# A change to a kernel

A Trainium2 kernel in Tile for eight cores. Each change is traced through the code before it is run; then its result is given, and at the end why.

## The inputs

From the reference program:

~~~python
kernel_name = 'mk_adaln_d1_jaxref_r8_b2aa2c'
~~~

The reference program's inputs, by name, type and shape, before any split over the cores:

~~~text
L0_attn_x: bfloat16 [32, 256, 128]
L0_attn_W_qkv: bfloat16 [3072, 128]
L0_attn_b_qkv: bfloat16 [3072]
L0_attn_W_o: bfloat16 [128, 1024]
L0_attn_b_o: bfloat16 [128]
L0_ffn_gate_weight: bfloat16 [32, 128]
L0_ffn_gate_bias: bfloat16 [32]
L0_ffn_w_gate: bfloat16 [32, 128, 64]
L0_ffn_w_up: bfloat16 [32, 128, 64]
L0_ffn_w_down: bfloat16 [32, 64, 128]
L0_ffn_shared_w_gate: bfloat16 [128, 64]
L0_ffn_shared_w_up: bfloat16 [128, 64]
L0_ffn_shared_w_down: bfloat16 [64, 128]
L0_ffn_anchor_w_gate: bfloat16 [16, 128, 32]
L0_ffn_anchor_w_up: bfloat16 [16, 128, 32]
L0_ffn_anchor_w_down: bfloat16 [16, 32, 128]
L0_c: bfloat16 [32, 128]
L0_wmod: bfloat16 [128, 768]
~~~

## The kernel

This version passes the check below.

~~~python
from contextlib import ExitStack
from concourse import mybir
from concourse.kernels.custom_comms.mesh import tile_mesh_allgather_device
F32 = mybir.dt.float32
BF16 = mybir.dt.bfloat16
ACT = mybir.ActivationFunctionType
ALU = mybir.AluOpType
AX = mybir.AxisListType
NEG = -1.0e30
def input_shard_spec():
    ax = ("core_a", "core_b", "hbm")
    return {"L0_attn_x": (ax, None, None), "L0_c": (ax, None)}
def kernel(tc, ins, outs):
    nc = tc.nc
    x, out = ins["L0_attn_x"], outs[0]
    rg = [list(range(8))]
    V, A, G = nc.vector, nc.scalar, nc.gpsimd
    def mm(o, lhsT, rhs, start, stop):
        nc.tensor.matmul(o, lhsT=lhsT, rhs=rhs, start=start, stop=stop, skip_group_check=True)
    es = ExitStack()
    with es:
        cp = es.enter_context(tc.sbuf_pool(name="const", bufs=1))
        wk = es.enter_context(tc.sbuf_pool(name="work", bufs=2))
        pt = es.enter_context(tc.sbuf_pool(name="pt", bufs=4))
        def ct(shape, dt, name):
            return cp.tile(shape, dt, name=name)
        X = ct([128, 8, 128], BF16, "X")
        xv = x.rearrange("b (p k) d -> p b (k d)", k=2)
        Xv = X[:].rearrange("p (b k) d -> p b (k d)", k=2)
        c4 = ct([4, 128], BF16, "c4")
        nc.scalar.dma_start(out=c4[:], in_=ins["L0_c"][:, :])
        A.preload_act_table_set("natural_log_exp_and_others")
        nc.sync.dma_start(out=Xv[:, 0], in_=xv[:, 0])
        wmod = ct([128, 768], BF16, "wmod")
        nc.sync.dma_start(out=wmod[:], in_=ins["L0_wmod"][:, :])
        Wn = ct([128, 8, 384], BF16, "Wn")
        wsrc = ins["L0_attn_W_qkv"].rearrange("(j p c) D -> p j (c D)", p=128, c=3)
        nc.scalar.dma_start(out=Wn[:, 0:4], in_=wsrc[:, 0:4])
        nc.sync.dma_start(out=Xv[:, 1], in_=xv[:, 1])
        b8 = ct([8, 384], BF16, "b8")
        nc.sync.dma_start(out=b8[:], in_=ins["L0_attn_b_qkv"].rearrange("(j e) -> j e", j=8))
        nc.sync.dma_start(out=Wn[:, 4:8], in_=wsrc[:, 4:8])
        cwB = ct([128, 20, 1024], BF16, "cwB")
        brow = cwB[0:1, 0:3].rearrange("o a b -> o (a b)")
        nc.sync.dma_start(out=brow, in_=ins["L0_attn_b_qkv"].rearrange("(o e) -> o e", o=1))
        nc.sync.dma_start(out=Xv[:, 2:4], in_=xv[:, 2:4])
        Won = ct([128, 1024], BF16, "Won")
        nc.sync.dma_start(out=Won[:], in_=ins["L0_attn_W_o"][:, :])
        borow = ct([1, 128], BF16, "borow")
        nc.sync.dma_start(out=borow[:], in_=ins["L0_attn_b_o"].rearrange("(o e) -> o e", o=1))
        gwn = ct([32, 128], BF16, "gwn")
        nc.sync.dma_start(out=gwn[:], in_=ins["L0_ffn_gate_weight"][:, :])
        gb16 = ct([128, 32], BF16, "gb16")
        nc.sync.dma_start(
            out=gb16[:],
            in_=ins["L0_ffn_gate_bias"].rearrange("(o e) -> o e", o=1).to_broadcast([128, 32]),
        )
        ones = ct([128, 128], BF16, "ones")
        V.memset(ones[:], 1.0)
        ident = ct([128, 128], BF16, "ident")
        G.memset(ident[:], 1.0)
        G.affine_select(
            out=ident[:], in_=ident[:], pattern=[[1, 128]], compare_op=ALU.is_equal,
            fill=0.0, base=0, channel_multiplier=-1,
        )
        eps1 = ct([128, 1], F32, "eps1")
        V.memset(eps1[:], 1e-5)
        eps2 = ct([128, 1], F32, "eps2")
        V.memset(eps2[:], 1.1920929e-07)
        mhalf = ct([128, 4], F32, "mhalf")
        V.memset(mhalf[:], -0.5)
        maskM = ct([128, 4, 128], BF16, "maskM")
        G.memset(maskM[:], 0.0)
        G.affine_select(
            out=maskM[:], in_=maskM[:], pattern=[[0, 4], [1, 128]], compare_op=ALU.is_ge,
            fill=NEG, base=0, channel_multiplier=-1,
        )
        WqT = ct([128, 8, 128], BF16, "WqT")
        WkT = ct([128, 8, 128], BF16, "WkT")
        WvT = ct([128, 8, 128], BF16, "WvT")
        wvf = WvT[:].rearrange("p a b -> p (a b)")
        WoTb = ct([128, 4, 8, 128], BF16, "WoTb")
        bcol = ct([128, 8], BF16, "bcol")
        bv = ct([128, 1024], BF16, "bv")
        G.memset(bv[:], 0.0)
        sel = ct([128, 128], BF16, "sel")
        V.memset(sel[:], 0.0)
        V.memset(sel[0:1, :], 1.0)
        mod = ct([128, 6, 4], F32, "mod")
        gaB = ct([128, 4, 128], BF16, "gaB")
        bob = ct([1, 4, 128], BF16, "bob")
        dgb = ct([128, 4, 128], BF16, "dgb")
        gwT = ct([128, 32], BF16, "gwT")
        nT = ct([128, 1024], BF16, "nT")
        qes = ExitStack()
        qkp = qes.enter_context(tc.sbuf_pool(name="qkp", bufs=1))
        qT = qkp.tile([128, 8, 1024], BF16, name="qT")
        kT = qkp.tile([128, 8, 1024], BF16, name="kT")
        X1 = ct([128, 8, 128], F32, "X1")
        h2T = ct([128, 1024], BF16, "h2T")
        cwT = ct([48, 1024], BF16, "cwT")
        outS = ct([128, 8, 128], BF16, "outS")
        cwd = nc.dram_tensor("cwd", [48, 1024], BF16)
        wg = ct([128, 42 * 64], BF16, "wg")
        wu = ct([128, 42 * 64], BF16, "wu")
        wd = ct([128, 21, 128], BF16, "wd")
        mps = es.enter_context(tc.psum_pool(name="mps", bufs=2))
        mcur = [mps]
        es2 = ExitStack()
        vps = es2.enter_context(tc.psum_pool(name="vps", bufs=1))
        def mtile(shape, dt, name="m"):
            return mcur[0].tile(shape, dt, name=name, tag="m")
        def rsqrt_act(o, i, scale, eps):
            A.activation(o, i, ACT.Ln, bias=eps, scale=scale)
            A.activation(o, o, ACT.Exp, scale=-0.5)
        scT = ct([128, 2, 4], BF16, "scT")
        def warm(n):
            ps = vps.tile([128, 4, 128], F32, name="vp")
            for _ in range(n):
                mm(ps[:], ones[:], ones[:].unsqueeze(1).to_broadcast([128, 4, 128]), True, True)
        def mod_a():
            cps = mtile([128, 4], BF16)
            nc.tensor.transpose(cps[:], c4[:], ident[0:4, 0:4])
            sg = wk.tile([128, 4], F32, name="sg")
            A.activation(sg[:], cps[:], ACT.Exp, scale=-1.0)
            V.tensor_scalar(sg[:], sg[:], 1.0, None, ALU.add)
            V.reciprocal(sg[:], sg[:])
            scf = wk.tile([128, 4], F32, name="scf")
            V.tensor_tensor(scf[:], sg[:], cps[:], ALU.mult)
            V.tensor_copy(scT[:, 0], scf[:])
            V.tensor_tensor(scT[:, 1], scf[:], scT[:, 0], ALU.subtract)
        def mod_b():
            mp = mtile([128, 6, 4], F32)
            for j in range(6):
                for v in range(2):
                    mm(mp[:, j], wmod[:, j * 128:(j + 1) * 128], scT[:, v], j == 0 and v == 0, v == 1)
            V.tensor_copy(mod[:], mp[:])
            cv = mod[:].rearrange("p (a c) b -> p a c b", a=2)[:, :, 1]
            V.tensor_scalar(cv, cv, 1.0, None, ALU.add)
        def gates():
            gv = mod[:].rearrange("p (a c) b -> p a c b", a=2)[:, :, 2]
            gc = ct([128, 2, 4], F32, "gc")
            sgn = ct([128, 2, 4], F32, "sgn")
            V.tensor_scalar(sgn[:], gv, 0.0, 2.0, ALU.is_ge, ALU.mult)
            V.tensor_scalar(sgn[:], sgn[:], -1.0, None, ALU.add)
            V.tensor_tensor(gc[:], gv, sgn[:], ALU.mult)
            V.scalar_tensor_tensor(gc[:], gc[:], 0.25, sgn[:], ALU.max, ALU.mult)
            dga = ct([128, 4, 128], BF16, "dga")
            for b in range(4):
                G.tensor_scalar(dga[:, b], ident[:], gc[:, 0, b:b + 1], 1.0, ALU.mult, ALU.mult)
            yield
            yield
            yield 2
            gp = mtile([128, 4, 128], F32)
            mm(gp[:], ones[:], dga[:], True, True)
            A.copy(gaB[:], gp[:])
            for b in range(4):
                G.tensor_scalar(dgb[:, b], ident[:], gc[:, 1, b:b + 1], 1.0, ALU.mult, ALU.mult)
            yield 2
            tp = mtile([128, 8, 128], BF16)
            for j in range(8):
                nc.tensor.transpose(tp[:, j], Won[:, j * 128:(j + 1) * 128], ident[:])
            woT = ct([128, 8, 128], BF16, "woT")
            A.copy(woT[:], tp[:])
            yield
            for b in range(4):
                G.tensor_tensor(WoTb[:, b], woT[:],
                                gaB[:, b].unsqueeze(1).to_broadcast([128, 8, 128]), ALU.mult)
                G.tensor_tensor(bob[:, b], borow[:], gaB[0:1, b], ALU.mult)
            tp = mtile([128, 32], BF16)
            nc.tensor.transpose(tp[:], gwn[:], ident[0:32, 0:32])
            V.tensor_copy(gwT[:], tp[:])
        def ln1(b):
            late = b >= 2
            st = wk.tile([128, 2, 6], F32, name="st")
            mv = wk.tile([128, 2, 2], F32, name="mv")
            for k in range(2):
                V.bn_stats(st[:, k], X[:, 2 * b + k])
            for k in range(2):
                V.bn_aggr(mv[:, k], st[:, k])
            rs = wk.tile([128, 2], F32, name="rs")
            if late:
                yield
                G.tensor_scalar(rs[:], mv[:, :, 1], 1e-5, 1.0, ALU.add, ALU.mult)
                G.tensor_tensor(rs[:], rs[:], mhalf[:, 0:2], ALU.pow)
            else:
                rsqrt_act(rs[:], mv[:, :, 1], 1.0, eps1[:])
            yield
            xh = wk.tile([128, 2, 128], BF16, name="xh")
            for k in range(2):
                (G if late else V).tensor_scalar(xh[:, k], X[:, 2 * b + k], mv[:, k, 0:1], rs[:, k:k + 1],
                                                 ALU.subtract, ALU.mult)
            yield
            if late:
                yield
            tp = mtile([128, 2, 128], BF16)
            for k in range(2):
                nc.tensor.transpose(tp[:, k], xh[:, k], ident[:])
            hT = wk.tile([128, 256], BF16, name="hT")
            hq = wk.tile([128, 256], BF16, name="hq")
            V.tensor_scalar(hT[:], tp[:].rearrange("p k t -> p (k t)"), mod[:, 1, b:b + 1], mod[:, 0, b:b + 1],
                            ALU.mult, ALU.add)
            (G if late else V).tensor_tensor(hq[:], hT[:], hT[:], ALU.mult)
            yield 2
            sq = mtile([128, 256], F32)
            mm(sq[:], ones[:], hq[:], True, True)
            rr = wk.tile([128, 256], F32, name="rr")
            rsqrt_act(rr[:], sq[:], 1.0 / 128, eps2[:])
            (G if late else V).tensor_tensor(
                nT[:, b * 256:b * 256 + 256].rearrange("f (p k) -> f k p", k=2),
                hT[:].rearrange("f (k p) -> f k p", k=2), rr[:].rearrange("f (k p) -> f k p", k=2), ALU.mult)
        def w_prep(c, W, g, eng):
            tp = mtile([128, 4, 128], BF16)
            for j in range(4):
                nc.tensor.transpose(tp[:, j], Wn[:, 4 * g + j, c * 128:(c + 1) * 128], ident[:])
            dst = W[:, 4 * g:4 * g + 4]
            if eng is A:
                A.copy(dst, tp[:])
            else:
                eng.tensor_copy(dst, tp[:])
        def bias_prep():
            tp = mtile([128, 8], BF16)
            nc.tensor.transpose(tp[:], b8[:].rearrange("j (p c) -> j c p", c=3)[:, 1], ident[0:8, 0:8])
            V.tensor_copy(bcol[:], tp[:])
        def wv_prep(g):
            tp = mtile([128, 4, 128], BF16)
            for j in range(4):
                nc.tensor.transpose(tp[:, j], Wn[:, 4 * g + j, 256:384], ident[:])
            wv = wvf.rearrange("p (g par j d) -> p g par j d", g=2, par=2, j=4)
            tv = tp[:].rearrange("p j (par d) -> p par j d", par=2)
            V.tensor_copy(wv[:, g], tv)
            bsrc = brow.rearrange("o (g j par d c) -> o g c par j d", g=2, j=4, par=2, c=3)
            bdst = bv[0:1, :].rearrange("o (g par j d) -> o g par j d", g=2, par=2, j=4)
            G.tensor_copy(bdst[:, g], bsrc[:, g, 2])
        def qk(b, jj, c):
            tsl = slice(b * 256, b * 256 + 256)
            W, dst = ((WqT, qT), (WkT, kT))[c]
            ps = mtile([128, 2, 256], F32)
            for i in range(2):
                mm(ps[:, i], W[:, 2 * jj + i], nT[:, tsl], True, True)
            d = dst[:, 2 * jj:2 * jj + 2, tsl]
            if c == 0:
                A.copy(d, ps[:])
            else:
                V.tensor_tensor(d, ps[:], bcol[:, 2 * jj:2 * jj + 2].unsqueeze(2).to_broadcast([128, 2, 256]),
                                ALU.add)
        units = [(b, g, par) for b in range(4) for g in range(2) for par in range(2)]
        st_ = {}
        def scores(u, half):
            b, g, par = units[u]
            P = slice(par * 64, par * 64 + 64)
            t0 = b * 256
            d = st_.setdefault(u, {})
            if half == 0:
                sp = d["sA"] = spA.tile([128, 2, 4, 128], F32, name="sA")
                nm = d["nA"] = pt.tile([128, 4], F32, name="nA")
                mm(sp[:, 0], ident[:], maskM[:], True, False)
                for i in range(4):
                    k0 = kT[P, 4 * g + i, t0:t0 + 128]
                    mm(sp[:, 0, i], k0, qT[P, 4 * g + i, t0:t0 + 128], False, True)
                    mm(sp[:, 1, i], k0, qT[P, 4 * g + i, t0 + 128:t0 + 256], i == 0, True)
                V.tensor_reduce(nm[:], sp[:].rearrange("p a i q -> p i a q"), AX.XY, ALU.max, negate=True)
            else:
                sp = d["sB"] = spB.tile([128, 4, 128], F32, name="sB")
                nm = d["nB"] = pt.tile([128, 4], F32, name="nB")
                mm(sp[:], ident[:], maskM[:], True, False)
                for i in range(4):
                    mm(sp[:, i], kT[P, 4 * g + i, t0 + 128:t0 + 256], qT[P, 4 * g + i, t0 + 128:t0 + 256],
                       False, True)
                V.tensor_reduce(nm[:], sp[:], AX.X, ALU.max, negate=True)
        def exps(u, half):
            d = st_[u]
            if half == 0:
                sm = d["sm"] = pt.tile([128, 8], F32, name="sm")
                P0 = d["P0"] = pt.tile([128, 4, 256], BF16, name="P0")
                for i in range(4):
                    A.activation(P0[:, i].rearrange("p (a q) -> p a q", a=2), d["sA"][:, 0:2, i], ACT.Exp,
                                 bias=d["nA"][:, i:i + 1], accum_out=sm[:, i:i + 1])
            else:
                sm = d["sm"]
                P1 = d["P1"] = pt.tile([128, 4, 128], BF16, name="P1")
                for i in range(4):
                    A.activation(P1[:, i], d["sB"][:, i], ACT.Exp, bias=d["nB"][:, i:i + 1],
                                 accum_out=sm[:, 4 + i:5 + i])
        def values(u):
            b, g, par = units[u]
            vp = vps.tile([128, 2, 256], F32, name="vp")
            vc = (2 * g + par) * 256
            t0 = b * 256
            mm(vp[:], sel[:], bv[:, vc:vc + 256].unsqueeze(1).to_broadcast([128, 2, 256]), True, False)
            for k in range(2):
                mm(vp[:, k], nT[:, t0 + k * 128:t0 + k * 128 + 128], wvf[:, vc:vc + 256], False, True)
            st_[u]["vp"] = vp
        def vscale(u):
            d = st_[u]
            r = pt.tile([128, 8], F32, name="r")
            V.reciprocal(r[:], d["sm"][:])
            Vs = pt.tile([128, 8, 64], BF16, name="Vs")
            V.tensor_tensor(Vs[:], d["vp"][:].rearrange("p k (i d) -> p (k i) d", d=64),
                            r[:].unsqueeze(2).to_broadcast([128, 8, 64]), ALU.mult)
            d["Vs"] = Vs
        zts = {}
        def zstep(u, ih, eng):
            b, g, _ = units[u]
            if b not in zts:
                zts[b] = wk.tile([128, 8, 256], BF16, name="zT")
            zp = mtile([128, 2, 256], F32)
            for par, uu in ((0, u - 1), (1, u)):
                P = slice(par * 64, par * 64 + 64)
                d = st_[uu]
                for j in range(2):
                    i = 2 * ih + j
                    mm(zp[P, j], d["Vs"][:, i], d["P0"][:, i], j == 0, False)
                    mm(zp[P, j, 128:256], d["Vs"][:, 4 + i], d["P1"][:, i], False, True)
            j0 = 4 * g + 2 * ih
            if eng is A:
                A.copy(zts[b][:, j0:j0 + 2], zp[:])
            else:
                V.tensor_copy(zts[b][:, j0:j0 + 2], zp[:])
        def outproj(b):
            zT = zts[b]
            yp = mtile([128, 2, 128], F32)
            for k in range(2):
                mm(yp[:, k], ident[:], X[:, 2 * b + k], k == 0, False)
                mm(yp[:, k], ones[0:1, :], bob[:, b], False, False)
                for j in range(8):
                    mm(yp[:, k], zT[:, j].rearrange("f (p k) -> f k p", k=2)[:, k], WoTb[:, b, j], False, j == 7)
            A.copy(X1[:, 2 * b:2 * b + 2], yp[:])
            yield
            src = X1[:, 2 * b:2 * b + 2]
            st = wk.tile([128, 2, 6], F32, name="st2")
            mv = wk.tile([128, 2, 2], F32, name="mv2")
            for k in range(2):
                V.bn_stats(st[:, k], src[:, k])
                V.bn_aggr(mv[:, k], st[:, k])
            rs = wk.tile([128, 2], F32, name="rs2")
            G.tensor_scalar(rs[:], mv[:, :, 1], 1e-5, 1.0, ALU.add, ALU.mult)
            G.tensor_tensor(rs[:], rs[:], mhalf[:, 0:2], ALU.pow)
            xh = wk.tile([128, 2, 128], BF16, name="xh2")
            for k in range(2):
                G.tensor_scalar(xh[:, k], src[:, k], mv[:, k, 0:1], rs[:, k:k + 1],
                                ALU.subtract, ALU.mult)
            yield
            yield
            tp = mtile([128, 2, 128], BF16)
            for k in range(2):
                nc.tensor.transpose(tp[:, k], xh[:, k], ident[:])
            V.tensor_scalar(h2T[:, b * 256:b * 256 + 256].rearrange("f (p k) -> f k p", k=2), tp[:],
                            mod[:, 4, b:b + 1], mod[:, 3, b:b + 1], ALU.mult, ALU.add)
            if b % 2:
                yield 2
                yield from router(b // 2)
        def router(hb):
            t0 = hb * 512
            lp = mtile([128, 4, 32], F32)
            for k in range(4):
                mm(lp[:, k], h2T[:, t0 + k * 128:t0 + (k + 1) * 128], gwT[:], k == 0, True)
            s = wk.tile([128, 4, 32], F32, name="s")
            if hb == 0:
                A.activation(s[:], lp[:], ACT.Exp, scale=-1.0)
                yield
                V.tensor_scalar(s[:], s[:], 1.0, None, ALU.add)
                V.reciprocal(s[:], s[:])
            else:
                A.activation(s[:], lp[:], ACT.Tanh, scale=0.5)
                yield
                V.tensor_scalar(s[:], s[:], 0.5, 0.5, ALU.mult, ALU.add)
            scb = wk.tile([128, 4, 4, 8], F32, name="scb")
            scf = scb[:].rearrange("p k a b -> p k (a b)")
            V.tensor_tensor(scf, s[:], gb16[:].unsqueeze(1).to_broadcast([128, 4, 32]), ALU.add)
            m8 = wk.tile([128, 4, 4, 8], F32, name="m8")
            for k in range(4):
                for a in range(4):
                    V.max(m8[:, k, a], scb[:, k, a])
                if k == 1:
                    yield
            gs = wk.tile([128, 4, 8], F32, name="gs")
            G.memset(gs[:], NEG)
            V.tensor_tensor(gs[:, :, 0:4], m8[:, :, :, 0], m8[:, :, :, 1], ALU.add)
            gm = wk.tile([128, 4, 8], F32, name="gm")
            for k in range(4):
                V.max(gm[:, k], gs[:, k])
            yield
            pen = wk.tile([128, 4, 4], F32, name="pen")
            V.tensor_tensor(pen[:], gs[:, :, 0:4], gm[:, :, 1:2].to_broadcast([128, 4, 4]), ALU.is_ge)
            V.tensor_scalar(pen[:], pen[:], -1.0, 1.0e30, ALU.add, ALU.mult)
            msk = wk.tile([128, 4, 4, 8], F32, name="msk")
            mskf = msk[:].rearrange("p k a b -> p k (a b)")
            V.tensor_tensor(
                msk[:].rearrange("p k a b -> p (k a) b"), scb[:].rearrange("p k a b -> p (k a) b"),
                pen[:].rearrange("p k a -> p (k a)").unsqueeze(2).to_broadcast([128, 16, 8]), ALU.add)
            t8 = wk.tile([128, 4, 8], F32, name="t8")
            for k in range(4):
                V.max(t8[:, k], mskf[:, k])
            w = wk.tile([128, 4, 32], F32, name="w")
            V.tensor_tensor(w[:], mskf, t8[:, :, 5:6].to_broadcast([128, 4, 32]), ALU.is_ge)
            V.tensor_tensor(w[:], w[:], s[:], ALU.mult)
            ws = wk.tile([128, 4], F32, name="ws")
            V.tensor_reduce(ws[:], w[:], AX.X, ALU.add)
            yield
            V.tensor_scalar(ws[:], ws[:], 1e-20, 5.0, ALU.add, ALU.mult)
            V.reciprocal(ws[:], ws[:])
            cw = wk.tile([128, 4, 48], BF16, name="cw")
            V.tensor_tensor(cw[:, :, 0:32], w[:], ws[:].unsqueeze(2).to_broadcast([128, 4, 32]), ALU.mult)
            oh = wk.tile([128, 4, 16, 2], F32, name="oh")
            V.tensor_tensor(oh[:].rearrange("p k a b -> p k (a b)"), mskf,
                            t8[:, :, 0:1].to_broadcast([128, 4, 32]), ALU.is_ge)
            oh2 = wk.tile([128, 4, 16], F32, name="oh2")
            V.tensor_tensor(oh2[:], oh[:, :, :, 0], oh[:, :, :, 1], ALU.max)
            V.tensor_scalar(cw[:, :, 32:48], oh2[:], 0.1, None, ALU.mult)
            yield
            tp = mtile([48, 4, 128], BF16)
            for k in range(4):
                nc.tensor.transpose(tp[:, k], cw[:, k], ident[:])
            hs = slice(t0, t0 + 512)
            V.tensor_copy(cwT[:, hs], tp[:].rearrange("p k t -> p (k t)"))
            nc.sync.dma_start(out=cwd[:, hs], in_=cwT[:, hs])
            ev = cwd[0:32, hs].rearrange("(m e) t -> e m t", e=2)
            for m0 in range(0, 16, 4):
                for e in range(2):
                    nc.sync.dma_start(out=cwB[e * 64:(e + 1) * 64, m0:m0 + 4, hs],
                                      in_=ev[e, m0:m0 + 4].unsqueeze(0).to_broadcast([64, 4, 512]))
            av = cwd[32:48, hs].rearrange("(m e) t -> e m t", e=4)
            for e in range(4):
                nc.sync.dma_start(out=cwB[e * 32:(e + 1) * 32, 16:20, hs],
                                  in_=av[e].unsqueeze(0).to_broadcast([32, 4, 512]))
        def moe_weights():
            V.tensor_copy(wg[0:1, 0:1], nT[0:1, 0:1])
            V.tensor_copy(wu[0:1, 0:1], nT[0:1, 0:1])
            V.tensor_copy(wd[0:1, 0:16, 0:1], nT[0:1, 0:16].unsqueeze(2))
            for t, n in ((wg, "gate"), (wu, "up")):
                nc.sync.dma_start(out=t[:, 0:2048].rearrange("h (e i) -> h e i", i=64),
                                  in_=ins["L0_ffn_w_" + n].rearrange("e h i -> h e i"))
                nc.sync.dma_start(out=t[:, 2048:2560].rearrange("h (e i) -> h e i", i=32),
                                  in_=ins["L0_ffn_anchor_w_" + n].rearrange("e h i -> h e i"))
                nc.sync.dma_start(out=t[:, 2560:2624], in_=ins["L0_ffn_shared_w_" + n][:, :])
            nc.sync.dma_start(out=wd[:, 0:16],
                              in_=ins["L0_ffn_w_down"].rearrange("(m e) i h -> (e i) m h", e=2))
            nc.sync.dma_start(out=wd[:, 16:20],
                              in_=ins["L0_ffn_anchor_w_down"].rearrange("(m e) i h -> (e i) m h", e=4))
            nc.sync.dma_start(out=wd[0:64, 20], in_=ins["L0_ffn_shared_w_down"][:, :])
        class Fill:
            def __init__(self):
                self.chains = []
            def add(self, g, slot=None):
                self.chains.append([g, slot])
            def step(self, slot=None):
                for c in list(self.chains):
                    if slot and c[1] and c[1] != slot:
                        continue
                    try:
                        c[1] = next(c[0])
                    except StopIteration:
                        self.chains.remove(c)
            def flush(self):
                while self.chains:
                    self.step()
        fill = Fill()
        ET = mybir.EngineType
        man = es.enter_context(tc.manual_schedule(engines={ET.PE, ET.Activation, ET.DVE}))
        with tc.psum_pool(name="pro", bufs=5) as pro:
            mcur[0] = pro
            l0, l1 = ln1(0), ln1(1)
            warm(5)
            next(l0)
            mod_a()
            warm(3)
            next(l0)
            warm(1)
            next(l1)
            mod_b()
            warm(1)
            next(l0)
            w_prep(0, WqT, 0, A)
            next(l1)
            w_prep(1, WkT, 0, V)
            bias_prep()
            w_prep(0, WqT, 1, A)
            next(l0, None)
            warm(3)
            qk(0, 0, 0)
            qk(0, 0, 1)
            qk(0, 1, 0)
            qk(0, 1, 1)
            mcur[0] = mps
        spA = es2.enter_context(tc.psum_pool(name="spA", bufs=2, reuse_waits="tile"))
        spB = es2.enter_context(tc.psum_pool(name="spB", bufs=1, reuse_waits="tile"))
        scores(0, 0)
        scores(0, 1)
        w_prep(1, WkT, 1, V)
        scores(1, 0)
        moe_weights()
        qkw = [(b, 2 * g + i, c) for b in range(4) for g in range(2) for i in range(2) for c in range(2)][4:]
        def nqk(n):
            for _ in range(n):
                if qkw:
                    qk(*qkw.pop(0))
        exps(0, 0)
        nqk(2)
        next(l1)
        exps(0, 1)
        nqk(2)
        scores(1, 1)
        wv_prep(0)
        next(l1, None)
        scores(2, 0)
        values(0)
        wv_prep(1)
        starts = {1: lambda: ln1(2), 2: gates, 5: lambda: ln1(3)}
        for u in range(1, 16):
            if u > 1:
                scores(u, 1)
            fill.step(1)
            exps(u, 0)
            nqk(2)
            vscale(u - 1)
            if u in starts:
                fill.add(starts[u]())
            fill.step(2)
            if u + 2 < 16:
                scores(u + 2, 0)
            exps(u, 1)
            if u >= 2:
                zstep(u - 1 - u % 2, u % 2, A if u >= 14 else V)
            values(u)
            if u in (5, 9, 13):
                fill.add(outproj((u - 5) // 4), 2)
        vscale(15)
        qes.close()
        es2.close()
        lp = es.enter_context(tc.sbuf_pool(name="late", bufs=1, reuse_waits="tile"))
        def fin():
            zstep(15, 0, A)
            zstep(15, 1, V)
            yield
            yield
            yield from outproj(3)
        fill.add(fin())
        every = [lp.tile([128, 8, 512], BF16, name=f"every{c}") for c in range(2)]
        def send(c):
            mine = outS[:, 4 * c:4 * c + 4].rearrange("p a b -> p (a b)")
            tile_mesh_allgather_device(tc, every[c][:], mine, "R p f -> S p R f", replica_groups=rg)
            for r in range(8):
                nc.sync.dma_start(
                    out=out[4 * r + 2 * c:4 * r + 2 * c + 2].rearrange("b (p k) d -> p b (k d)", k=2),
                    in_=every[c][:, r].rearrange("p (b a) -> p b a", b=2))
        lw = es.enter_context(tc.sbuf_pool(name="lw", bufs=6, reuse_waits="tile"))
        def warm2(n):
            ps = mtile([128, 4, 128], F32)
            for _ in range(n):
                mm(ps[:], ones[:], ones[:].unsqueeze(1).to_broadcast([128, 4, 128]), True, True)
        with tc.psum_pool(name="gup", bufs=2, reuse_waits="tile") as gp:
            items = [(c, m) for c in range(2) for m in [20] + list(range(20))]
            acc = {}
            def front(i):
                c, m = items[i]
                hs = slice(c * 512, c * 512 + 512)
                n = 64 if m == 20 else 128
                g_ = gp.tile([128, 512], F32, name="g_")
                u_ = gp.tile([128, 512], F32, name="u_")
                mm(g_[0:n], wg[:, m * 128:m * 128 + n], h2T[:, hs], True, True)
                mm(u_[0:n], wu[:, m * 128:m * 128 + n], h2T[:, hs], True, True)
                s_ = lw.tile([128, 512], BF16, name="s_")
                A.activation(s_[0:n], g_[0:n], ACT.Silu)
                return g_, u_, s_, n
            def mid(i, fr):
                c, m = items[i]
                hs = slice(c * 512, c * 512 + 512)
                g_, u_, s_, n = fr
                a_ = lw.tile([128, 512], BF16, name="a_")
                V.tensor_tensor(a_[0:n], u_[0:n], s_[0:n], ALU.mult)
                if m < 20:
                    a2 = lw.tile([128, 512], BF16, name="a2")
                    eng = G if m % 5 in (0, 2, 4) else V
                    eng.tensor_tensor(a2[:], a_[:], cwB[:, m, hs], ALU.mult)
                    a_ = a2
                return a_, n
            def back(i, am):
                c, m = items[i]
                a_, n = am
                if m == 20:
                    acc[c] = gp.tile([128, 512], F32, name="op")
                mm(acc[c][:], wd[0:n, m], a_[0:n], m == 20, m == 19)
                if m == 19:
                    fo = wk.tile([128, 512], BF16, name="fo")
                    A.copy(fo[:], acc[c][:])
                    fp = gp.tile([128, 4, 128], F32, name="op")
                    for t in range(4):
                        fv = fo[:, t // 2 * 256:t // 2 * 256 + 256].rearrange("f (p k) -> f k p", k=2)
                        mm(fp[:, t], fv[:, t % 2], dgb[:, 2 * c + t // 2], t == 0, True)
                    V.tensor_tensor(outS[:, 4 * c:4 * c + 4], fp[:], X1[:, 4 * c:4 * c + 4], ALU.add)
                    send(c)
            fr, am = {}, {}
            N = len(items)
            for i in range(N + 5):
                if i == 20:
                    fill.flush()
                if i < 4:
                    warm2(1)
                if i < N:
                    fr[i] = front(i)
                if 0 <= i - 1 < N:
                    am[i - 1] = mid(i - 1, fr.pop(i - 1))
                if i < 20:
                    fill.step()
                if 0 <= i - 5 < N:
                    back(i - 5, am.pop(i - 5))
~~~

## The check

Each version is built for the chip and then run in the instruction-level simulator with its race detector on. The run must end, and the outputs must be finite and agree with the reference within bounds. A version can fail by a data race, a semaphore race, a deadlock, NaN or inf, wrong values, a read of memory that it has not written, or a refusal by the build. The simulator fills memory that was never written with NaN and refuses most reads of bytes that still belong to an earlier tile. Tile gives a tile its slot at its first write; tiles of one tag take their slots in the order in which the code first writes them, while other ready work may be reordered; a deadlock over slots is found when the kernel is built.

## Change 1, to the kernel above

~~~diff
--- before.py
+++ after.py
@@ -287,6 +287,7 @@
             vp = vps.tile([128, 2, 256], F32, name="vp")
             vc = (2 * g + par) * 256
             t0 = b * 256
+            mm(vp[:], ones[:], ones[:].unsqueeze(1).to_broadcast([128, 4, 128]), True, True)
             mm(vp[:], sel[:], bv[:, vc:vc + 256].unsqueeze(1).to_broadcast([128, 2, 256]), True, False)
             for k in range(2):
                 mm(vp[:, k], nT[:, t0 + k * 128:t0 + k * 128 + 128], wvf[:, vc:vc + 256], False, True)
@@ -319,14 +320,14 @@
                 V.tensor_copy(zts[b][:, j0:j0 + 2], zp[:])
         def outproj(b):
             zT = zts[b]
-            yp = mtile([128, 2, 128], F32)
-            for k in range(2):
-                mm(yp[:, k], ident[:], X[:, 2 * b + k], k == 0, False)
-                mm(yp[:, k], ones[0:1, :], bob[:, b], False, False)
+            for k in range(2):
+                yp = mtile([128, 128], F32)
+                mm(yp[:], ident[:], X[:, 2 * b + k], True, False)
+                mm(yp[:], ones[0:1, :], bob[:, b], False, False)
                 for j in range(8):
-                    mm(yp[:, k], zT[:, j].rearrange("f (p k) -> f k p", k=2)[:, k], WoTb[:, b, j], False, j == 7)
-            A.copy(X1[:, 2 * b:2 * b + 2], yp[:])
-            yield
+                    mm(yp[:], zT[:, j].rearrange("f (p k) -> f k p", k=2)[:, k], WoTb[:, b, j], False, j == 7)
+                A.copy(X1[:, 2 * b + k], yp[:])
+                yield 2 if k == 0 else None
             src = X1[:, 2 * b:2 * b + 2]
             st = wk.tile([128, 2, 6], F32, name="st2")
             mv = wk.tile([128, 2, 2], F32, name="mv2")
@@ -372,10 +373,11 @@
             for k in range(4):
                 for a in range(4):
                     V.max(m8[:, k, a], scb[:, k, a])
-                if k == 1:
+                if k in (0, 2):
                     yield
             gs = wk.tile([128, 4, 8], F32, name="gs")
             G.memset(gs[:], NEG)
+            yield
             V.tensor_tensor(gs[:, :, 0:4], m8[:, :, :, 0], m8[:, :, :, 1], ALU.add)
             gm = wk.tile([128, 4, 8], F32, name="gm")
             for k in range(4):
@@ -392,6 +394,7 @@
             t8 = wk.tile([128, 4, 8], F32, name="t8")
             for k in range(4):
                 V.max(t8[:, k], mskf[:, k])
+            yield
             w = wk.tile([128, 4, 32], F32, name="w")
             V.tensor_tensor(w[:], mskf, t8[:, :, 5:6].to_broadcast([128, 4, 32]), ALU.is_ge)
             V.tensor_tensor(w[:], w[:], s[:], ALU.mult)
@@ -402,6 +405,7 @@
             V.reciprocal(ws[:], ws[:])
             cw = wk.tile([128, 4, 48], BF16, name="cw")
             V.tensor_tensor(cw[:, :, 0:32], w[:], ws[:].unsqueeze(2).to_broadcast([128, 4, 32]), ALU.mult)
+            yield
             oh = wk.tile([128, 4, 16, 2], F32, name="oh")
             V.tensor_tensor(oh[:].rearrange("p k a b -> p k (a b)"), mskf,
                             t8[:, :, 0:1].to_broadcast([128, 4, 32]), ALU.is_ge)
@@ -568,7 +572,12 @@
                 hs = slice(c * 512, c * 512 + 512)
                 g_, u_, s_, n = fr
                 a_ = lw.tile([128, 512], BF16, name="a_")
-                V.tensor_tensor(a_[0:n], u_[0:n], s_[0:n], ALU.mult)
+                if m < 20 and m % 3:
+                    us = lw.tile([128, 512], BF16, name="us")
+                    A.copy(us[0:n], u_[0:n])
+                    V.tensor_tensor(a_[0:n], us[0:n], s_[0:n], ALU.mult)
+                else:
+                    V.tensor_tensor(a_[0:n], u_[0:n], s_[0:n], ALU.mult)
                 if m < 20:
                     a2 = lw.tile([128, 512], BF16, name="a2")
                     eng = G if m % 5 in (0, 2, 4) else V
@@ -593,7 +602,7 @@
             fr, am = {}, {}
             N = len(items)
             for i in range(N + 5):
-                if i == 20:
+                if i == 21:
                     fill.flush()
                 if i < 4:
                     warm2(1)
@@ -601,7 +610,6 @@
                     fr[i] = front(i)
                 if 0 <= i - 1 < N:
                     am[i - 1] = mid(i - 1, fr.pop(i - 1))
-                if i < 20:
-                    fill.step()
+                fill.step()
                 if 0 <= i - 5 < N:
                     back(i - 5, am.pop(i - 5))
~~~

### Trace

1. The diff, hunk by hunk.
 - `values`: one more matmul into `vp` (pool `vps`, one bank), from `ones`.
 - `outproj`: one `[128, 2, 128]` PSUM tile becomes two `[128, 128]` tiles of tag `m`; the single yield becomes two, the first with value 2.
 - `router`: the yield after `k == 1` becomes yields after `k` 0 and 2, and three more yields are added: after the `gs` memset, after `t8`, after the `cw` product.
 - `mid`: for `m < 20 and m % 3`, ScalarE copies `u_` to a new SBUF tile `us` (pool `lw`).
 - Tail loop: flush moves from `i == 20` to `i == 21`.
 - Tail loop: `fill.step()` loses its `if i < 20`.

2. `values`. The new line writes all of `vp[:]` with start True, and the next, `mm(vp[:], sel[:], ...True, False)`, starts again. By the Trainium skill's PSUM page, `first_mm` clears the bits of the bank and overwrites, so the ones product leaves no trace in the result. Both matmuls are on TensorE, and PSUM writes land in issue order. The free shape of the output is 2 by 256 and that of the moving operand 4 by 128; both hold 512 elements. The instruction streams elements, so the values are harmless, but whether the builder compares the dimensions one by one is not shown. That stays a small open risk of refusal.

3. `outproj`, the arithmetic. Each `yp` has 128 fp32 columns, with its own start on the `ident` matmul and accumulation after it. The bias and eight `zT` terms add as before. `A.copy(X1[:, 2 * b + k], yp[:])` has a `[128, 128]` output and input, legal for ScalarE from PSUM. Each tile is copied before the yield, so no tag `m` slot is held across other users' first writes.

4. Does the later second half of `outproj` lose its `zT`? Tag `zT` has two slots. The tile for `b=2` is first written at `u=10` through `zstep(9, ...)`. `outproj(0)` is added at `u=5` and reads at `u=6` and `u=7`. The tile for `b=3` is first written at `u=14`; `outproj(1)` reads at `u=10` and `u=11`. Both reads come earlier in the code, which settles it.

5. Schedule of the router, before the change. `fill.add(outproj((u - 5) // 4), 2)` stands after `fill.step(2)`, so `outproj(1)`, added at `u=9`, first runs at `u=10`, slot 2. `Fill.step` skips a chain whose stored value differs from the slot asked for; None runs in either.
 - u=10 slot 2: projection. u=11 slot 1: stats. u=11 slot 2: empty. u=12 slot 1: transposes, `yield 2`.
 - u=12 slot 2: `lp`, Exp. u=13: the maxima and `gm`. u=14 slot 1: to `ws`. u=14 slot 2: `cw` and `oh`.
 - u=15 slot 1: transposes, `cwT`, and the DMAs into `cwB[..., 0:512]`.
 So before the change the DMA writes of the first half were traced one slot before the loop over `u` ended.

6. The same chain after the change.
 - u=10 slot 1: skipped. u=10 slot 2: k=0, yields 2.
 - u=11 slot 1: skipped, value 2. u=11 slot 2: k=1, yields None.
 - u=12 slot 1: stats. u=12 slot 2: second of the paired yields.
 - u=13 slot 1: transposes into `h2T`, `yield 2`. u=13 slot 2: `lp` and Exp, yield.
 - u=14 slot 1: reciprocal, `scb`, maxima of k=0, yield. u=14 slot 2: k=1 and 2, yield.
 - u=15 slot 1: k=3, memset of `gs`, yield. u=15 slot 2: `gs`, `gm`, yield.
 The loop over `u` ends here. Five pieces remain: `pen` to `t8`; `w` and `ws`; `cw`; `oh`; and last the transposes with the DMAs to `cwd` and `cwB`.

7. Where do those five pieces run? After the loop come `vscale(15)`, the pool closes and `fill.add(fin())`; none of them steps the chain. In the tail loop the one `fill.step()` per trip stands after `front` and `mid`.
 - i=0: `pen` to `t8`. i=1: `w`, `ws`. i=2: `cw`. i=3: `oh`. i=4: the DMAs.
 The flush at `i == 21` is far later and cannot bring them forward.

8. Who reads `cwB` first? `items[0]` is `(0, 20)`, which skips the product. `items[1]` is `(0, 0)`. At i=2, `mid(1, ...)` runs `eng.tensor_tensor(a2[:], a_[:], cwB[:, m, hs], ALU.mult)` with m=0, `eng` GpSimd, columns 0:512. That is traced before the step of i=2, and two trips before the DMAs of i=4. At i=3 the item with m=1 reads on VectorE, and at i=4 m=2 reads ahead of that trip's step.

9. Could anything else have filled `cwB[:, 0, 0:512]`? The only earlier write is the bias DMA into `brow = cwB[0:1, 0:3]`, which covers partition 0 alone. Partitions 1 to 127 are unwritten. Could Tile place the DMAs before the read? Tile derives dependencies from the order of the code: the read comes first and the later DMA waits for it as a write after read. The wrong order is therefore enforced, not raced. `cwB` is in `const`, opened first, so no earlier tile owned those bytes; they hold the simulator's NaN fill.

10. What follows. `a2` for m=0 is NaN on 127 partitions, as for m=1 and 2. `back` contracts `a2` with `wd` into `acc[0]`, so every column becomes NaN, and it goes on through `fo`, `fp` and `outS` into the gather and `out`.

11. The remaining hunks. For the second half, the flush at i=21 precedes `front(21)`, which reads `h2T[:, 512:1024]`, and `mid(22)` at i=23, the first product with `cwB[..., 512:1024]`; the order holds. Steps on an empty list do nothing. `us` is written by ScalarE from PSUM and read by VectorE; bf16 in SBUF is legal. Six slots of 1 KiB take 6 KiB per partition. Listing the pools roughly gives about 105 for `const`, 26 for `wk`, 17 for `pt`, 16 for `late` and 24 for `lw`, near 190 KiB against about 208; there is room.

12. Weighing. The sure fault is the read of `cwB` at i=2 to 4 before the router's DMAs are issued, on every schedule. Its cause is a read of bytes not yet written; since no earlier tile held them, it should appear as NaN, in `a2` and then in the output. A refusal over the 2 by 256 against 4 by 128 shapes is possible and would come sooner, but nothing printed supports it. The forecast is NaN, with an unwritten-read report as the near alternative.

Verdict before the run: it produces NaN or inf (chance of passing: 4 in 100).

### Result

The version read memory that it had not written, or went out of bounds.

~~~text
concourse.bass_interp.WorkerFailure: Worker process crashed during simulation: 1 (exit code 1), 2 (exit code 1), 3 (exit code 1), 4 (exit code 1), 5 (exit code 1), 6 (exit code 1), 7 (exit code 1), 8 (exit code 1)
Worker 1 raised RuntimeError: Attempt to read data for sbuf tensor cwB_116 (id: 11) accessed memory that's partially uninitialized
(The other workers' errors are in this exception's `raised`, and on stderr.)
~~~

## Trying a fix

Step 8 of the trace found this fault, steps 6 and 7 the delay behind it. The message's cwB_116 is `cwB`, partly uninitialized because only `brow` filled partition 0. The router's five remaining pieces must be traced before the read at i=2; draining them before `fin()` joins keeps every new yield.

~~~diff
--- before.py
+++ after.py
@@ -540,4 +540,5 @@
             yield
             yield from outproj(3)
+        fill.flush()
         fill.add(fin())
         every = [lp.tile([128, 8, 512], BF16, name=f"every{c}") for c in range(2)]
~~~

The flush traces the first router's DMAs and the end of `outproj(2)` before `front(0)`, so the read at i=2 waits for them. Each tag `m` tile is still drained before a yield, so no slot cycle appears. The `fin()` chain ends at i=16, before i=21 and the reads of the second half. What remains is a hidden fault, mainly the extra bf16 rounding through `us` against the bounds; it is of the size of the rounding of `a_`. Chance of passing: 90 in 100.

The patched version passed the check.

The run confirms that the unwritten read is gone and that no hidden fault, the extra rounding through `us` included, fails the check; it was not run on a chip. The patch cures the fault. All the change's lines stay, but the router's five pieces no longer interleave with the tail trips. Three `fill.step()` calls at the same place would also do by the code: `oh` at i=0, the DMAs at i=1.

## Why change 1 failed

The deciding rule is Tile's, not a line of the kernel: dependencies follow the traced order, so a later DMA waits behind the read instead of feeding it.

In the passing kernel only the length of the chain protected the read: its last piece fell inside the loop over `u`. A chip would be harmed as well (not run): by the code the products would use stale SBUF bytes.

The trace in hindsight. The cause was reached and the moment too, but the form in which it shows was forecast wrongly. Steps 6 to 8 decided it.

Step 10, "`a2` for m=0 is NaN on 127 partitions", and step 12, "it should appear as NaN", are false: the simulator refused the read of `cwB` itself, so no NaN reached `a2` or `out`. Step 12 kept the unwritten-read report only as "the near alternative".

Reaching simulation settles the doubts of steps 2 and 11: the build accepted the 2 by 256 output with the 4 by 128 operand, and the pools fit. No second fault was named, and none showed in the patched version.

To carry over. When yields are added to a chain that is stepped from fixed places, count its pieces against the steps left before the first reader of what its last piece writes. Expect the checker to refuse a partly unwritten SBUF read such as this `tensor_tensor` operand at that read.
